# A change to a kernel

A Trainium2 kernel in Tile for eight cores. Each change is traced through the code before it is run; then its result is given, and at the end why.

## The inputs

From the reference program:

~~~python
kernel_name = 'mk_xattn_ffn_d1_seqx_r4_6b7252'
~~~

The reference program's inputs, by name, type and shape, before any split over the cores:

~~~text
x: bfloat16 [2, 512, 1024]
ctx_4096: bfloat16 [2, 1024, 1024]
L0_xattn_x1_scale: bfloat16 [1]
L0_xattn_x1_zp: bfloat16 [1]
L0_xattn_x2_scale: bfloat16 [1]
L0_xattn_x2_zp: bfloat16 [1]
L0_ffn_gate_w: bfloat16 [8, 1024]
L0_ffn_base_w: bfloat16 [1024, 1024]
L0_ffn_base_b: bfloat16 [1024]
L0_ffn_lora_A: bfloat16 [8, 16, 1024]
L0_ffn_lora_B: bfloat16 [8, 1024, 16]
~~~

## The kernel

This version passes the check below.

~~~python
from concourse import bass, mybir
from concourse.libnrt import PhysicalAddress, get_dma_mask_from_physical, logical_to_physical_core_id
from concourse.masks import make_identity
F32 = mybir.dt.float32
BF16 = mybir.dt.bfloat16
F16 = mybir.dt.float16
ALU = mybir.AluOpType
AF = mybir.ActivationFunctionType
ET = mybir.EngineType
P = 128
D = 1024
E = 8
R = 16
EPS = 1e-5
OFF = 1024.0
HALF = 512
Q = 256
AG = R + 1
QR = 32
CQ = (1, 0, 2, 3)
def input_shard_spec():
    return {
        "x": ("core_a", ("core_b", "hbm"), None),
        "ctx_4096": ("core_a", None, None),
        "L0_ffn_lora_B": (None, ("core_a", "core_b", "hbm"), None),
        "L0_ffn_lora_A": (("core_a", "core_b", "hbm"), None, None),
        "L0_ffn_gate_w": (("core_a", "core_b", "hbm"), None),
    }
def _phys(logical, arm):
    return logical_to_physical_core_id(logical % 128, arm.node_id_4, trn_type="TRN2")
def kernel(tc, ins, outs):
    nc = tc.nc
    out = outs[0][:, :, :].flatten_outer_dims()
    x = ins["x"][:, :, :].flatten_outer_dims()
    ctx = ins["ctx_4096"][:, :, :].flatten_outer_dims()
    W = ins["L0_ffn_base_w"][:, :]
    Bv = ins["L0_ffn_base_b"]
    A = ins["L0_ffn_lora_A"][:, :, :]
    LB, G = ins["L0_ffn_lora_B"][:, :, :], ins["L0_ffn_gate_w"][:, :]
    sc = [ins[f"L0_xattn_{n}"] for n in ("x1_scale", "x2_scale", "x2_zp", "x1_zp")]
    v, s, g, pe, sy = nc.vector, nc.scalar, nc.gpsimd, nc.tensor, nc.sync
    with (
        tc.sbuf_pool(name="const", bufs=1) as cp,
        tc.sbuf_pool(name="work", bufs=1) as wp,
        tc.psum_pool(name="pst", bufs=3) as pst,
        tc.psum_pool(name="psm", bufs=1) as psm,
    ):
        def col(nm, n=1, dt=F32):
            return cp.tile([P, n], dt, name=nm)
        eva = wp.tile([P, 8, 9, AG + 1], BF16, name="eva")
        ev = [wp.tile([P, 8, 8, QR], BF16, name=f"ev{q}") for q in range(4)]
        BT = wp.tile([P, 8, 1, P], BF16, name="BT")
        res = [wp.tile([P, 8, Q], BF16, name=f"res{q}") for q in range(4)]
        mine = [wp.tile([P, Q], BF16, name=f"mine{q}") for q in range(4)]
        srow = cp.tile([1, 4], BF16, name="srow")
        idh = cp.tile([P, P], F16, name="idh")
        W2 = 2 * QR
        wa = wp.tile([W2 + AG, D], BF16, name="wa")
        def load_scal(eng, i):
            eng.dma_start(srow[:, i : i + 1], sc[i][:].rearrange("(a b) -> a b", b=1))
        with tc.manual_schedule():
            for i in (0, 3):
                load_scal(g, i)
            g.dma_start(wa[W2 + R :, :], G)
            zt = cp.tile([P, HALF], BF16, name="zt")
            v.memset(zt[:], 0.0)
            bvt = wp.tile([P, D], BF16, name="bvt")
            v.memset(bvt[:], 0.0)
            g.dma_start(bvt[0:1], Bv[:].rearrange("(a b) -> a b", a=1))
            make_identity(nc, idh[:])
        with (
            tc.manual_schedule(),
            tc.collective(
                replica_groups=[list(range(8))],
                shared_outs=[t[:] for t in [eva, BT] + ev + res],
                sems=14,
            ) as cc,
        ):
            nhalf = col("nhalf")
            v.memset(nhalf[:], -0.5)
            R2 = cp.tile([P, P], BF16, name="R2")
            v.memset(R2[:], 0.0)
            ws = wp.tile([P, D], BF16, name="ws")
            v.memset(ws[2 * QR :], 0.0)
            onesm = cp.tile([P, P], BF16, name="onesm")
            v.memset(onesm[:], 1.0)
            sha = wp.tile([P, 9, QR + AG + 1], BF16, name="sha")
            v.memset(sha[:, :, QR + AG :], 0.0)
            xt = wp.tile([P, D], BF16, name="xt")
            cv = ctx.rearrange("(h p j) n -> p h j n", h=2, j=4)
            ct = [wp.tile([P, 2, D], BF16, name=f"ct{c}") for c in range(4)]
            lbt = wp.tile([P, E, R], BF16, name="lbt")
            def load_ctx(lo, hi):
                c, n = lo // 2048, hi - lo
                sy.dma_start(
                    ct[c][:].rearrange("p j n -> p (j n)")[:, lo % 2048 : lo % 2048 + n],
                    cv[:, c // 2].rearrange("p j n -> p (j n)")[:, lo % 4096 : lo % 4096 + n],
                )
            Wv = W.rearrange("(q r i) d -> q r i d", q=4, i=QR)
            def load_w(eng, dst, pair):
                pid = eng.partition_id()
                eng.dma_start(dst, Wv[pair : pair + 2, bass.ds(pid, 1)].rearrange("q r i d -> q (r i) d"))
            for h in range(2):
                sy.dma_start(xt[:, h * HALF : (h + 1) * HALF], x[:, h * HALF : (h + 1) * HALF])
            load_ctx(0, 1408)
            load_scal(sy, 1)
            load_scal(sy, 2)
            load_ctx(1408, 2048)
            load_ctx(2 * D, 3 * D)
            sy.dma_start(wa[W2 : W2 + R, :], A.rearrange("e r d -> (e r) d"))
            for j in range(3, 8):
                load_ctx(j * D, (j + 1) * D)
            warm = col("warm")
            s.activation(warm[:], zt[:, 0:1], AF.Sigmoid)
            onesc = col("onesc", 1, F16)
            v.memset(onesc[:], 1.0)
            onesr = cp.tile([1, P], BF16, name="onesr")
            v.memset(onesr[:], 1.0)
            wmean = cp.tile([P, 8, QR], BF16, name="wmean")
            v.memset(wmean[:], 0.0)
            v.memset(wa[0:1, 0:Q], 0.0)
            load_w(s, wa[0:W2], 0)
            sy.dma_start(lbt[:], LB.rearrange("e p r -> p e r"))
            load_w(sy, ws[0:W2], 2)
            idb = cp.tile([P, P], BF16, name="idb")
            dummy = psm.tile([P, HALF], F32, name="o1")
            def keep_warm(n):
                for _ in range(n):
                    pe.matmul(dummy[:], zt[:, 0:P], zt[:], start=True, stop=True)
            smt = psm.tile([P, HALF], F32, name="sm")
            scal = psm.tile([P, 8], F32, name="o0")
            keep_warm(7)
            pe.matmul(scal[:, 0:3], onesr[:], srow[:, 0:3], start=True, stop=True)
            st1 = cp.tile([P, 2, 6], F32, name="st1")
            for h in range(2):
                v.bn_stats(st1[:, h, :], xt[:, h * HALF : (h + 1) * HALF])
            mv1 = col("mv1", 2)
            v.bn_aggr(mv1[:], st1[:])
            rs = col("rs", 2)
            zo = col("zo", 2)
            sv = col("sv")
            rs1, z1o, rs2, z2o = rs[:, 0:1], zo[:, 0:1], rs[:, 1:2], zo[:, 1:2]
            rstd1 = col("rstd1")
            ve1 = col("ve1")
            nm1 = col("nm1")
            v.tensor_scalar(ve1[:], mv1[:, 1:2], EPS, None, op0=ALU.add)
            g.tensor_tensor(rstd1[:], ve1[:], nhalf[:], op=ALU.pow)
            v.reciprocal(rs[:], scal[:, 0:2])
            v.tensor_scalar(z2o, scal[:, 2:3], OFF, None, op0=ALU.add)
            v.tensor_copy(sv[:], scal[:, 0:1])
            keep_warm(1)
            v.tensor_scalar(nm1[:], mv1[:, 0:1], -1.0, None, op0=ALU.mult)
            rcs, cs0, hif, ff, cs = (col(nm) for nm in ("rcs", "cs0", "hif", "ff", "cs"))
            hib = col("hib", 1, BF16)
            L = cp.tile([P, P], BF16, name="L")
            v.tensor_mul(rcs[:], rs1, rs2)
            v.tensor_mul(cs0[:], sv[:], scal[:, 1:2])
            pe.matmul(smt[:, 0:1], onesr[:], srow[:, 3:4], start=True, stop=True)
            keep_warm(1)
            v.tensor_copy(hib[:], rcs[:])
            nz1 = col("nz1")
            q2 = [wp.tile([P, 2, D], F16, name=f"q2_{c}") for c in range(4)]
            def p1(eng, b, lo=0, hi=D):
                o_, i_ = q2[b // 2][:, b % 2, lo:hi], ct[b // 2][:, b % 2, lo:hi]
                if eng is s:
                    s.activation(o_, i_, AF.Identity, scale=rs2, bias=z2o)
                else:
                    eng.tensor_scalar(o_, i_, rs2, z2o, op0=ALU.mult, op1=ALU.add)
            y = [psm.tile([P, HALF], F32, name=f"y{h}") for h in range(2)]
            q1 = wp.tile([P, D], F16, name="q1")
            q1T = wp.tile([P, 2, 4, P], F16, name="q1T")
            def p2(b, lo=0, hi=D):
                o_ = q2[b // 2][:, b % 2, lo:hi]
                v.tensor_scalar(o_, o_, OFF, OFF + 255.0, op0=ALU.max, op1=ALU.min)
            def mm1(b, hs=(0, 1)):
                for h in hs:
                    pe.matmul(
                        y[h][:],
                        q1T[:, b // 4, b % 4, :],
                        q2[b // 2][:, b % 2, h * HALF : (h + 1) * HALF],
                        start=False,
                        stop=b == 7,
                    )
            a1 = col("a1")
            v.tensor_mul(a1[:], rstd1[:], rs1)
            v.tensor_scalar(z1o, smt[:, 0:1], OFF, None, op0=ALU.add)
            v.tensor_copy(hif[:], hib[:])
            nb1 = col("nb1")
            v.tensor_scalar(nb1[:], nm1[:], a1[:], z1o, op0=ALU.mult, op1=ALU.add)
            v.tensor_copy(idb[:], idh[:])
            p1(s, 0)
            p1(g, 1)
            shw = wp.tile([P, 3, 8, QR], BF16, name="shw")
            tpa = pst.tile([P, 8, W2 + AG + 1], BF16, name="tp")
            for k in range(8):
                pe.transpose(tpa[:, k, 0 : W2 + AG], wa[:, k * P : (k + 1) * P], idb[0 : W2 + AG, 0 : W2 + AG])
            lg = smt[:, P : P + E * R].rearrange("p (e r) -> p e r", r=R)
            rsum = scal[:, 4:5]
            wsum = smt[:, 272 : 272 + QR + AG]
            tpq = [pst.tile([P, 4, P], F16, name="tp") for _ in range(2)]
            def quant(eng, h):
                sl = slice(h * HALF, (h + 1) * HALF)
                eng.tensor_scalar(q1[:, sl], xt[:, sl], a1[:], nb1[:], op0=ALU.mult, op1=ALU.add)
            def clamp(h):
                sl = slice(h * HALF, (h + 1) * HALF)
                v.tensor_scalar(q1[:, sl], q1[:, sl], OFF, OFF + 255.0, op0=ALU.max, op1=ALU.min)
                for j in range(4):
                    pe.transpose(tpq[h][:, j, :], q1[:, bass.ds(h * HALF + j, P, step=4)], idh[:])
            quant(v, 0)
            v.tensor_mul(ff[:], cs0[:], hif[:])
            quant(g, 1)
            clamp(0)
            v.tensor_scalar(L[:], idb[:], hif[:], None, op0=ALU.mult)
            for h in range(2):
                sl = slice(h * HALF, (h + 1) * HALF)
                pe.matmul(y[h][:], L[:], xt[:, sl], start=True, stop=False)
            p1(g, 3)
            p1(s, 2, 0, HALF)
            s.copy(sha[:, 0:8, 0 : QR + AG], tpa[:, :, QR : W2 + AG])
            p1(s, 2, HALF, D)
            p2(0)
            def put_q1T(lo, hi):
                v.tensor_scalar(q1T[:, 0, lo:hi], tpq[0][:, lo:hi], z1o, ff[:], op0=ALU.subtract, op1=ALU.mult)
            v.scalar_tensor_tensor(nz1[:], z1o, -1.0, ff[:], op0=ALU.mult, op1=ALU.mult)
            put_q1T(0, 2)
            for k in range(8):
                pe.matmul(wsum, onesm[:], sha[:, k, 0 : QR + AG], start=k == 0, stop=k == 7)
            mm1(0)
            clamp(1)
            p2(1)
            mm1(1)
            p1(s, 4, 0, HALF + Q)
            put_q1T(2, 4)
            p2(2)
            def add_rsum(lo, hi):
                for k in range(lo, hi):
                    pe.matmul(rsum, q1T[:, k // 4, k % 4, :], onesc[:], start=k == 0, stop=k == 7)
            add_rsum(0, 4)
            mm1(2)
            wdiag = cp.tile([QR, QR], F32, name="wdiag")
            wcol = cp.tile([QR, 1], F32, name="wcol")
            v.scalar_tensor_tensor(
                wdiag[:], wsum[0:QR, 0:QR], 1.0, idb[0:QR, 0:QR], op0=ALU.mult, op1=ALU.mult, accum_out=wcol[:]
            )
            p2(3)
            mm1(3)
            s.activation(q1T[:, 1], tpq[1][:], AF.Identity, scale=ff[:], bias=nz1[:])
            s.copy(sha[:, 8, QR : QR + AG], wsum[:, QR:])
            v.tensor_copy(sha[0:QR, 8, QR + AG :], wcol[:])
            p1(g, 4, HALF + Q, D)
            def send(i, dst, src):
                return cc.remote_dma_broadcast_einops(
                    dst, src, remote_sem=cc.sems[i], repeat="R p k q -> S p R k q", local_sem=cc.sems[3]
                )
            p1(g, 5, HALF, D)
            p1(g, 6, HALF, D)
            inc = send(0, eva[:], sha[:, :, QR:])
            p1(g, 7, HALF + Q, D)
            p2(4)
            mm1(4)
            p1(v, 5, 0, HALF)
            add_rsum(4, 8)
            p1(s, 6, 0, HALF)
            for h in (1, 0):
                p2(5, h * HALF, (h + 1) * HALF)
                mm1(5, (h,))
            v.reciprocal(cs[:], hif[:])
            p1(v, 7, 0, HALF)
            p1(s, 7, HALF, HALF + Q)
            s.copy(shw[:, 0], tpa[:, :, 0:QR])
            ecs = col("ecs")
            s.activation(R2[0:1], onesr[:], AF.Identity, scale=hif[0:1])
            s.activation(ecs[:], hif[:], AF.Square, scale=EPS**0.5)
            for h in range(2):
                p2(6, h * HALF, (h + 1) * HALF)
                mm1(6, (h,))
            sbt = cp.tile([P, 1, P], BF16, name="sbt")
            tpt = pst.tile([P, P], BF16, name="tp")
            tpw = psm.tile([P, 2, 8, QR], BF16, name="o1")
            def turn_w():
                for c in range(2):
                    for k in range(8):
                        rows = slice(c * QR, (c + 1) * QR)
                        pe.transpose(tpw[:, c, k], ws[:, k * P : (k + 1) * P], idb[:, rows])
            mrx = col("mrx")
            v.tensor_mul(mrx[:], mv1[:, 0:1], hif[:])
            nz2o = col("nz2o")
            v.tensor_scalar(nz2o[:], z2o, -1.0, None, op0=ALU.mult)
            for h in range(2):
                p2(7, h * HALF, (h + 1) * HALF)
                mm1(7, (h,))
            ctr = col("ctr")
            v.tensor_scalar(ctr[:], rsum, nz2o[:], mrx[:], op0=ALU.mult, op1=ALU.subtract)
            pe.transpose(tpt[:], lbt[:].rearrange("p e r -> p (e r)"), idb[:])
            turn_w()
            inc += send(0, ev[0][:], sha[:, 0:8, 0:QR])
            cc.wait_inc(cc.sems[0], inc, acquire=[eva[:], ev[0][:]])
            inc = send(1, ev[1][:], shw[:, 0])
            xr = wp.tile([P, D], BF16, name="xr")
            ss = col("ss", 2)
            v.tensor_scalar(xr[:, 0:HALF], y[0][:], ctr[:], None, op0=ALU.add, op1=ALU.add, accum_out=ss[:, 0:1])
            s.activation(xr[:, HALF:], y[1][:], AF.Identity, bias=ctr[:], accum_out=ss[:, 1:2])
            g.tensor_tensor(
                wmean[0:QR],
                idb[0:QR, 0:QR].unsqueeze(1).broadcast_to([QR, 8, QR]),
                eva[0:QR, :, 8, AG:].broadcast_to([QR, 8, QR]),
                op=ALU.mult,
            )
            ncz = col("ncz")
            corr = col("corr")
            v.tensor_mul(ncz[:], nz2o[:], cs[:])
            v.tensor_scalar(sbt[:, 0], tpt[:], 2.0, None, op0=ALU.mult)
            v.tensor_copy(shw[:, 1], tpw[:, 0])
            inc += send(1, BT[:], sbt[:])
            cc.wait_inc(cc.sems[1], inc, acquire=[ev[1][:], BT[:]])
            nmean = col("nmean")
            v.tensor_scalar(nmean[:], ss[:, 0:1], ss[:, 1:2], -1.0 / D, op0=ALU.add, op1=ALU.mult)
            v.tensor_mul(corr[:], rsum, ncz[:])
            junk = wp.tile([P, D], BF16, name="junk")
            vv = col("vv")
            s.activation(junk[:], xr[:], AF.Square, scale=D**-0.5, accum_out=vv[:])
            inc = send(2, ev[2][:], shw[:, 1])
            xrT = wp.tile([P, 8, P], BF16, name="xrT")
            def turn(h):
                tpx = pst.tile([P, 4, P], BF16, name="tp")
                for k in range(4):
                    pe.transpose(tpx[:, k, :], xr[:, (h * 4 + k) * P : (h * 4 + k + 1) * P], idb[:])
                v.tensor_copy(xrT[:, h * 4 : h * 4 + 4], tpx[:])
            turn(0)
            turn(1)
            dmean = cp.tile([P, P], BF16, name="dmean")
            m2 = col("m2")
            g.tensor_mul(m2[:], nmean[:], nmean[:])
            g.tensor_scalar(dmean[:], idb[:], nmean[:], 0.0, op0=ALU.mult, op1=ALU.add)
            v.tensor_copy(shw[:, 2], tpw[:, 1])
            g.tensor_scalar(m2[:], m2[:], -1.0, ecs[:], op0=ALU.mult, op1=ALU.add)
            rstd = col("rstd")
            vs = col("vs")
            g.tensor_add(vs[:], vv[:], m2[:])
            g.tensor_tensor(rstd[:], vs[:], nhalf[:], op=ALU.pow)
            def add_bias(lo, hi):
                h, sl = lo // HALF, slice(lo % HALF, (hi - 1) % HALF + 1)
                pe.matmul(y[h][:, sl], R2[:], bvt[:, lo:hi], start=False, stop=True, skip_group_check=True)
            add_bias(0, HALF)
            add_bias(HALF, HALF + Q)
            x2b = wp.tile([P, D], F32, name="x2b")
            def put_x2b(lo, hi):
                h, sl = lo // HALF, slice(lo % HALF, (hi - 1) % HALF + 1)
                s.activation(x2b[:, lo:hi], y[h][:, sl], AF.Identity, scale=cs[:], bias=corr[:])
            mbs = cp.tile([P, P], BF16, name="mbs")
            mb = psm.tile([P, P], F32, name="o1")
            cc.wait_inc(cc.sems[2], inc, acquire=[ev[2][:]])
            inc = send(7, ev[3][:, :, 0:4], shw[:, 2, 0:4])
            put_x2b(Q, HALF)
            lgg = pst.tile([P, E], F32, name="tp")
            def gates(ks):
                for k in ks:
                    pe.matmul(
                        lgg[:], dmean[:] if k == 8 else xrT[:, k, :], eva[:, :, k, R : R + 1], start=k == 0, stop=k == 7
                    )
            def lows(ks):
                for k in ks:
                    pe.matmul(
                        lg, dmean[:] if k == 8 else xrT[:, k, :], eva[:, :, k, 0:R], start=k == 0, stop=k == 7
                    )
            gates(range(4))
            lows(range(4))
            gates((8, 4, 5, 6, 7))
            lows((8, 4))
            pe.matmul(mb[:], onesm[:], dmean[:], start=True, stop=True)
            lows((5, 6, 7))
            s.copy(mbs[:], mb[:])
            o = [psm.tile([P, Q], F32, name=nm) for nm in ("o0", "o1", "y0", "y1")]
            xnT = wp.tile([P, 8, P], BF16, name="xnT")
            def mm2(q, ks=range(8)):
                for k in ks:
                    pe.matmul(o[q][:], (xnT if q else xrT)[:, k, :], ev[q][:, :, k, :], start=k == 0, stop=False)
                if not q and ks[-1] == 7:
                    pe.matmul(o[q][:], mbs[:], wmean[:], start=False, stop=False)
            top = col("top", 8)
            v.max(top[:], lgg[:])
            gl = col("gl", E)
            v.tensor_scalar(gl[:], lgg[:], 2.0, None, op0=ALU.mult)
            wm = col("wm", E)
            v.tensor_tensor(wm[:], lgg[:], top[:, 1:2].broadcast_to([P, E]), op=ALU.is_ge)
            z = col("z", E)
            v.scalar_tensor_tensor(
                z[:], gl[:], top[:, 0:1], top[:, 1:2].broadcast_to([P, E]), op0=ALU.subtract, op1=ALU.subtract
            )
            lowm = cp.tile([P, E, R], BF16, name="lowm")
            v.tensor_mul(lowm[:], lg, wm[:].unsqueeze(2).broadcast_to([P, E, R]))
            mm2(0, range(5))
            def centre(eng, lo, hi):
                eng.tensor_tensor(
                    xnT[:, lo:hi], xrT[:, lo:hi], mbs[:].unsqueeze(1).broadcast_to([P, hi - lo, P]), op=ALU.add
                )
            centre(g, 4, 8)
            centre(v, 0, 3)
            tpl = pst.tile([P, P], BF16, name="tp")
            pe.transpose(tpl[:], lowm[:].rearrange("p e r -> p (e r)"), idb[:])
            sg = cp.tile([P, E, R], F16, name="sg")
            s.activation(sg[:], z[:].unsqueeze(2).broadcast_to([P, E, R]), AF.Sigmoid, scale=rstd[:])
            lowT = cp.tile([P, P], BF16, name="lowT")
            v.tensor_copy(lowT[:], tpl[:])
            mm2(0, (5,))
            put_x2b(0, Q)
            sgT = pst.tile([P, P], F16, name="tp")
            pe.transpose(sgT[:], sg[:].rearrange("p e r -> p (e r)"), idh[:])
            mm2(0, (6, 7))
            wlT = cp.tile([P, P], BF16, name="wlT")
            v.tensor_mul(wlT[:], lowT[:], sgT[:])
            centre(v, 3, 4)
            def finish(q):
                cl = slice(CQ[q] * Q, (CQ[q] + 1) * Q)
                pe.matmul(o[q][:].rearrange("p (r d) -> p r d", r=2), wlT[:], BT[:, 2 * CQ[q] : 2 * CQ[q] + 2, 0, :], start=False, stop=True)
                v.scalar_tensor_tensor(mine[q][:], o[q][:], rstd[:], x2b[:, cl], op0=ALU.mult, op1=ALU.add)
            def sem(q, r):
                if r >= 4:
                    return cc.sems[(4, 5, 6, 0)[q]]
                if q < 2 and r == 1:
                    return cc.sems[12 + q]
                return cc.sems[8 + q]
            def target(arm):
                me = arm.logical % 8
                dst = _phys(arm.logical - me, arm)
                return me, PhysicalAddress.from_phys(dst), get_dma_mask_from_physical(arm.pa.phys, dst)
            def result(arm, q):
                me, pa, mask = target(arm)
                cc.remote_dma(
                    res[q][:, me, :],
                    mine[q][:],
                    remote_sem=sem(q, me),
                    pid=pa.pnc,
                    routing_id=pa.rid,
                    dma_engine_mask=mask,
                    local_sem=cc.sems[3],
                )
            mm2(1, (0,))
            finish(0)
            for arm in tc.SwitchCoreId([ET.Pool]):
                if arm.logical % 8:
                    result(arm, 0)
            inc += send(7, ev[3][:, :, 4:8], shw[:, 2, 4:8])
            cc.wait_inc(cc.sems[7], inc, acquire=[ev[3][:]])
            mm2(1, (1, 2, 4, 5, 6, 7, 3))
            finish(1)
            add_bias(HALF + Q, D)
            put_x2b(HALF, D)
            for q in (2, 3):
                mm2(q)
                finish(q)
            outv = out.rearrange("(r p) f -> p r f", p=P)
            sources = [sha[:], shw[:], sbt[:]] + [m[:] for m in mine]
            for arm in tc.SwitchCoreId([ET.Pool, ET.SP, ET.Activation]):
                me = arm.logical % 8
                base = arm.logical - me
                if me:
                    for q in (1, 2, 3):
                        result(arm, q)
                    cc.wait_inc(
                        cc.sems[3],
                        7 * g.remote_dma_broadcast_local_sem_inc + 4 * target(arm)[2].bit_count(),
                        acquire_for_writing=sources,
                        block_collective=True,
                    )
                else:
                    bits = [0] + [
                        get_dma_mask_from_physical(_phys(base + r, arm), arm.pa.phys).bit_count()
                        for r in range(1, 8)
                    ]
                    def store(eng, q, lo, hi):
                        src = res[q][:, lo:hi] if lo else mine[q][:].unsqueeze(1)
                        if lo:
                            cc.wait_inc(sem(q, lo), sum(bits[lo:hi]), acquire=[src])
                        eng.dma_start(outv[:, lo:hi, CQ[q] * Q : (CQ[q] + 1) * Q], src)
                    for eng, q, lo, hi in (
                        (g, 0, 0, 1),
                        (g, 0, 1, 2),
                        (g, 1, 0, 1),
                        (sy, 0, 2, 4),
                        (g, 1, 1, 2),
                        (sy, 0, 4, 8),
                        (s, 1, 2, 4),
                        (sy, 1, 4, 8),
                        (g, 2, 0, 1),
                        (g, 3, 0, 1),
                        (sy, 2, 1, 4),
                        (sy, 2, 4, 8),
                        (sy, 3, 1, 4),
                        (sy, 3, 4, 8),
                    ):
                        store(eng, q, lo, hi)
                    cc.wait_inc(
                        cc.sems[3],
                        7 * g.remote_dma_broadcast_local_sem_inc,
                        acquire_for_writing=sources[:3],
                        block_collective=True,
                    )
~~~

## The check

Each version is built for the chip and then run in the instruction-level simulator with its race detector on. The run must end, and the outputs must be finite and agree with the reference within bounds. A version can fail by a data race, a semaphore race, a deadlock, NaN or inf, wrong values, a read of memory that it has not written, or a refusal by the build. The simulator fills memory that was never written with NaN and refuses most reads of bytes that still belong to an earlier tile. Tile gives a tile its slot at its first write; tiles of one tag take their slots in the order in which the code first writes them, while other ready work may be reordered; a deadlock over slots is found when the kernel is built.

## Change 1, to the kernel above

~~~diff
--- before.py
+++ after.py
@@ -102,10 +102,10 @@
                 eng.dma_start(dst, Wv[pair : pair + 2, bass.ds(pid, 1)].rearrange("q r i d -> q (r i) d"))
             for h in range(2):
                 sy.dma_start(xt[:, h * HALF : (h + 1) * HALF], x[:, h * HALF : (h + 1) * HALF])
-            load_ctx(0, 1408)
+            load_ctx(0, 1440)
             load_scal(sy, 1)
             load_scal(sy, 2)
-            load_ctx(1408, 2048)
+            load_ctx(1440, 2048)
             load_ctx(2 * D, 3 * D)
             sy.dma_start(wa[W2 : W2 + R, :], A.rearrange("e r d -> (e r) d"))
             for j in range(3, 8):
@@ -142,20 +142,21 @@
             rs1, z1o, rs2, z2o = rs[:, 0:1], zo[:, 0:1], rs[:, 1:2], zo[:, 1:2]
             rstd1 = col("rstd1")
             ve1 = col("ve1")
-            nm1 = col("nm1")
             v.tensor_scalar(ve1[:], mv1[:, 1:2], EPS, None, op0=ALU.add)
             g.tensor_tensor(rstd1[:], ve1[:], nhalf[:], op=ALU.pow)
+            v.tensor_copy(idb[:], idh[:])
             v.reciprocal(rs[:], scal[:, 0:2])
             v.tensor_scalar(z2o, scal[:, 2:3], OFF, None, op0=ALU.add)
             v.tensor_copy(sv[:], scal[:, 0:1])
+            pe.matmul(smt[:, 0:1], onesr[:], srow[:, 3:4], start=True, stop=True)
             keep_warm(1)
-            v.tensor_scalar(nm1[:], mv1[:, 0:1], -1.0, None, op0=ALU.mult)
+            nrs = col("nrs")
+            v.scalar_tensor_tensor(nrs[:], mv1[:, 0:1], -1.0, rs1, op0=ALU.mult, op1=ALU.mult)
             rcs, cs0, hif, ff, cs = (col(nm) for nm in ("rcs", "cs0", "hif", "ff", "cs"))
             hib = col("hib", 1, BF16)
             L = cp.tile([P, P], BF16, name="L")
             v.tensor_mul(rcs[:], rs1, rs2)
             v.tensor_mul(cs0[:], sv[:], scal[:, 1:2])
-            pe.matmul(smt[:, 0:1], onesr[:], srow[:, 3:4], start=True, stop=True)
             keep_warm(1)
             v.tensor_copy(hib[:], rcs[:])
             nz1 = col("nz1")
@@ -181,13 +182,11 @@
                         start=False,
                         stop=b == 7,
                     )
+            v.tensor_scalar(z1o, smt[:, 0:1], OFF, None, op0=ALU.add)
             a1 = col("a1")
             v.tensor_mul(a1[:], rstd1[:], rs1)
-            v.tensor_scalar(z1o, smt[:, 0:1], OFF, None, op0=ALU.add)
-            v.tensor_copy(hif[:], hib[:])
             nb1 = col("nb1")
-            v.tensor_scalar(nb1[:], nm1[:], a1[:], z1o, op0=ALU.mult, op1=ALU.add)
-            v.tensor_copy(idb[:], idh[:])
+            v.scalar_tensor_tensor(nb1[:], nrs[:], rstd1[:], z1o, op0=ALU.mult, op1=ALU.add)
             p1(s, 0)
             p1(g, 1)
             shw = wp.tile([P, 3, 8, QR], BF16, name="shw")
@@ -207,6 +206,7 @@
                 for j in range(4):
                     pe.transpose(tpq[h][:, j, :], q1[:, bass.ds(h * HALF + j, P, step=4)], idh[:])
             quant(v, 0)
+            v.tensor_copy(hif[:], hib[:])
             v.tensor_mul(ff[:], cs0[:], hif[:])
             quant(g, 1)
             clamp(0)
~~~

### Trace

1. Hunk by hunk.
   - Hunk 1: the split of `ct[0]`'s load moves from column 1408 to 1440.
   - Hunk 2: `nm1` goes and `nrs` (one [128,1] fp32 column in `cp`) arrives. The `idb` copy moves up on VectorE. The matmul into `smt[:, 0:1]` (tag `sm`) moves above a `keep_warm(1)`.
   - Hunk 3: `z1o` moves above `a1`, `nb1` is rewritten, and the `hif` and `idb` copies leave this place.
   - Hunk 4: the `hif` copy lands after `quant(v, 0)`.
   - No collective semaphore or loop changes.

2. Does the new split leave a gap in `ct[0]`? For `load_ctx(0, 1440)`, c = 0 and n = 1440, so columns 0..1439 of 2048 are filled from the same offsets of `cv[:, 0]`. For `load_ctx(1440, 2048)`, n = 608 and columns 1440..2047 are filled. 1440 + 608 = 2048, with no overlap. `p1(s, 0)` reads columns 0..1023, inside the first load. `p1(g, 1)` reads 1024..2047, spanning both as it did at 1408, and its waits come from the tracked tile accesses. The start of 2880 bytes is a multiple of 2.

3. Does anything still read `nm1`? Its only reader was the old `nb1` line, now replaced. `mrx` reads `mv1[:, 0:1]` directly. No stale name remains.

4. `nrs` = (mean × -1) × `rs1`. `mv1` is written by `v.bn_aggr`, and `rs1` is `rs[:, 0:1]`, written by `v.reciprocal(rs[:], scal[:, 0:2])` above. All three operands are fp32 [128,1] in SBUF starting at partition 0, so no two inputs start in different quadrants. The immediate scalar is legal, as in the passing `nz1` line.

5. New `nb1` = `nrs` × `rstd1` + `z1o` = -mean·rs1·rstd1 + z1o. The old one was -mean × (rstd1·rs1) + z1o. The formula is the same, with only the order of fp32 rounding altered. `q1` is fp16 near 1024, where the step is 1, so a last-bit change could flip a rare rounding tie by one quantum. That does not build into a visible error. The pointer scalar `rstd1[:]` is written by `g.tensor_tensor(... op=ALU.pow)` earlier in the text, and Tile makes the cross-engine wait. `z1o` is written just before `a1`, so it precedes `nb1`.

6. Is `idb` declared and its source ready at the earlier copy? `idb = cp.tile(...)` stands before `dummy`. `idh` is filled by `make_identity(nc, idh[:])` in the first block. Readers of `idb` begin with the `tpa` transposes, later in the text. Could the earlier copy stall VectorE in a cycle? GpSimd's work before the pow needs only `ve1`, which VectorE issues before the `idb` copy. `make_identity` precedes that pow and depends on nothing in this block. No cycle forms.

7. The `smt` matmul now precedes `keep_warm(1)` on TensorE. It reads `srow[:, 3:4]`, loaded by `load_scal(g, 3)` in the first block, and `onesr`, set by memset before the `scal` matmul that already used it. The bank is `sm`, apart from `scal` in `o0` and `dummy` in `o1`, so VectorE's reads of `scal` do not meet it. Its `start=True` clears a bank in which no group is open; `wsum`, the next group there, comes long after.

8. VectorE reads `smt[:, 0:1]` for `z1o`; can TensorE's `wsum` write meet that read? The read comes earlier in the text, and Tile serializes two engines on one bank within a tensor. `wsum` also needs `sha`, copied from `tpa`.

9. Does any line use `hif` before its new place? Between the old and new positions stand `nb1`, `p1`, the `tpa` transposes, definitions and `quant(v, 0)`. They use `a1`, `nb1`, `rs2`, `z2o`, `wa` and `idb`, among others, but not `hif`. The first reader is `v.tensor_mul(ff[:], cs0[:], hif[:])`, directly after the copy. `L`, `cs`, `R2`, `ecs` and `mrx` follow. `hib` is written well above. The Trainium skill's VectorE page says program order alone does not protect such a back-to-back read, but Tile emits the same-engine wait.

10. Space: one column replaces another of the same size, so the total is unchanged. The order in which the code first writes the `tp` tiles is untouched, so they take their slots in the same order as before.

11. Weighing: no fault was found. The riskiest access is the new `nb1`, reading `rstd1` from GpSimd and `z1o` from the moved `smt` matmul. It closes on `v.tensor_scalar(z1o, smt[:, 0:1], ...)` and the pow line, both earlier in the text and tracked. The forecast is that this version passes.

Verdict before the run: it passes the check (chance of passing: 94 in 100).

### Result

The version passed the check.

## Why change 1 passed

A near version read memory that it had not written, or went out of bounds:

~~~text
concourse.bass_interp.WorkerFailure: Worker process crashed during simulation: 1 (exit code 1), 2 (exit code 1), 3 (exit code 1), 4 (exit code 1), 6 (exit code 1), 7 (exit code 1), 8 (exit code 1)
Worker 1 raised RuntimeError: Attempt to read data for sbuf tensor idb_188 (id: 40) accessed memory that's uninitialized
(The other workers' errors are in this exception's `raised`, and on stderr.)
~~~

From that version to this one:

~~~diff
--- before.py
+++ after.py
@@ -145,4 +145,5 @@
             v.tensor_scalar(ve1[:], mv1[:, 1:2], EPS, None, op0=ALU.add)
             g.tensor_tensor(rstd1[:], ve1[:], nhalf[:], op=ALU.pow)
+            v.tensor_copy(idb[:], idh[:])
             v.reciprocal(rs[:], scal[:, 0:2])
             v.tensor_scalar(z2o, scal[:, 2:3], OFF, None, op0=ALU.add)
@@ -207,5 +208,4 @@
             quant(v, 0)
             v.tensor_copy(hif[:], hib[:])
-            v.tensor_copy(idb[:], idh[:])
             v.tensor_mul(ff[:], cs0[:], hif[:])
             quant(g, 1)
~~~

The easiest place to break was `idb`. Its first readers are the `tpa` transposes, `pe.transpose(tpa[:, k, 0 : W2 + AG], ..., idb[0 : W2 + AG, 0 : W2 + AG])`, which stand before `quant(v, 0)`. The rule comes from the code and the message: a read waits only for writes that the program has already traced, so the write must stand earlier in the text.

Here `v.tensor_copy(idb[:], idh[:])` follows the `rstd1` pow, well above the transposes. `idh` is filled by `make_identity(nc, idh[:])` in the first block. In the kernel before the change the copy stood just before `p1(s, 0)`, also above them.

The near version had the copy after `v.tensor_copy(hif[:], hib[:])`, below `quant(v, 0)` and so below the transposes. Its message names `idb_188` as read while uninitialized. It does not name the instruction; the first `tpa` transpose is the likely reader, since no earlier line reads `idb`. The two versions differ only in where that copy stands.

The other edits hold as well. `nrs` is written after `rs1` and read by `nb1` after `rstd1` and `z1o`. `hif` is written directly before `ff`, its first reader. The loads of 1440 and 608 columns fill 2048.

On a chip. No chip run of this version is shown, and a pass in the simulator leaves that open.

The trace in hindsight. Step 6 decided it: it names the `tpa` transposes as the first readers of `idb` and puts the moved copy above them, which is the order the near version lacked.

Step 6 has one false "only": "GpSimd's work before the pow needs only `ve1`". The pow also reads `nhalf[:]`, and the first block's `bvt` DMA on GpSimd follows `v.memset(bvt[:], 0.0)`. Both memsets come earlier on VectorE, so still no cycle.

Step 11 called `nb1` the riskiest access; the near run points at `idb` instead. Step 5's claim that rounding flips do not matter was a guess, and the pass settles it for the test's inputs.

To carry over. When a change moves the one write of a shared tile such as an identity, find the first reader of that tile in program order and check that the write still stands above it, including readers on other engines.
